# A change to a kernel

A Trainium2 kernel in raw Bass. Each change is traced through the code before it is run; then its result is given, and at the end why.

## The kernel

This version passes the check below. Parts that the changes do not touch are left out, as marked.

~~~python
import concourse.bass as bass
from concourse import mybir
from concourse.alu_op_type import AluOpType as ALU
from contextlib import ExitStack
F32 = mybir.dt.float32
F32R = mybir.dt.float32r
U32 = mybir.dt.uint32
I32 = mybir.dt.int32
ACT = mybir.ActivationFunctionType
AX = mybir.AxisListType
ds = bass.ds
P = 128
# ... lines 13 to 16 left out
NT = TOK // P
# ... lines 18 to 20 left out
TPB = NB // P
# ... lines 22 to 61 left out
def layer_norm(nc, tag, x_sb, xnT, ident, rms=None, rows=None, loads=None):
    UT = 4
    with ExitStack() as ctx:
# ... lines 65 to 166 left out
        def _(pe):
            pe.sem_inc(transposed, UT)
            pe.sem_inc(copied, UT)
            with pe.Fori(0, NT // UT) as turn:
                for j in range(UT):
# ... lines 172 to 174 left out
                    for c in range(KD):
                        ins = nc.tensor.transpose(xT[:, j, c * P:(c + 1) * P], xn[:, j, c * P:(c + 1) * P], ident[:, :])
                    ins.then_inc(transposed, 1)
def cross_attention(nc, tag, x_sb, ident, x_sel, pair_mask, ctxT, wq, wk, wv, wo, bq, bv, bo, source=None):
# ... lines 179 to 188 left out
    WARM = 24
# ... lines 190 to 228 left out
    ORDER = PROLOGUE + [op for s in range(STEPS) for op in step_ops(s)] + [("P", STEPS - 1), ("S", B - 1), ("W", B // 2 - 1)]
# ... lines 230 to 236 left out
    with ExitStack() as ctx:
# ... lines 238 to 292 left out
        def loads(sp):
            if source is not None:
                sp.dma_start(ident[:, :], source[1]).then_inc(ident_in, 16)
# ... lines 296 to 378 left out
        def _(pe):
# ... lines 380 to 390 left out
            def turn_rows(pair):
# ... lines 392 to 394 left out
                for j in range(2):
                    for c in range(KD):
                        ins = nc.tensor.transpose(score_ps[:, pair % 2, (c * 2 + j) * P:(c * 2 + j + 1) * P],
                                                  xn[:, (2 * pair + j) % UT, c * P:(c + 1) * P], ident[:, :])
# ... lines 399 to 433 left out
            def turn_maxes(op):
                dst = open_bank(op)
                pe.wait_ge(max_done, op[1] + 1)
                for c in range(KD):
                    ins = nc.tensor.transpose(dst[:, c * P:(c + 1) * P],
                                              neg_max[:, c, :, :].rearrange("p j n -> p (j n)"), ident[:, :])
# ... lines 440 to 531 left out
            for n in range(WARM):
                nc.tensor.transpose(score_ps[:, 2 + n % 2, 0:P], ident[:, :], ident[:, :])
# ... lines 534 to 828 left out
def self_attention(nc, x_sb, ident, a):
# ... lines 830 to 833 left out
    with ExitStack() as ctx:
# ... lines 835 to 933 left out
        def _(pe):
            def turn_rows(t):
                pe.wait_ge(xn_done, t + 1)
                for c in range(KD):
                    ins = nc.tensor.transpose(normed_rows()[:, c * P:(c + 1) * P], xn[:, t % 2, c * P:(c + 1) * P], ident[:, :])
# ... lines 939 to 969 left out
            def turn(t, half):
# ... lines 971 to 973 left out
                for i in range(HALF):
                    ins = nc.tensor.transpose(
                        pT_ps[:, i, :], probs[:, t % 2, half * HALF + i, :, :].rearrange("p s k -> p (s k)"),
                        ident[:, :])
# ... lines 978 to 1125 left out
def experts(nc, x_sb, ident, a):
    with ExitStack() as ctx:
# ... lines 1128 to 1141 left out
        scattered = sem("m_scattered")
        stored = [sem(f"m_stored{j}") for j in range(2)]
        with ExitStack() as inner:
            route(nc, inner, x_sb, ident, a, w1, w2, w3, rms_w, prob, slot, block_expert, slot_rows,
                  rms_in, w_in, zeroed, zero_out, scattered)
        with ExitStack() as inner:
            expert_blocks(nc, inner, ident, w1, w2, w3, rms_w, block_expert, slot_rows, slot_out,
                          w_in, scattered, stored)
# ... lines 1150 to 1178 left out
def route(nc, ctx, x_sb, ident, a, w1, w2, w3, rms_w, prob, slot, block_expert, slot_rows,
          rms_in, w_in, zeroed, zero_out, scattered):
    sb, ps, sem = alloc(nc, ctx)
    WARM = 56
# ... lines 1183 to 1215 left out
    both = sb("m_both", [P, NE, NT])
    upto = sb("m_upto", [P, NE, NT])
    before = sb("m_before", [P, NE, NT])
    count = sb("m_count", [P, NE])
    over = sb("m_over", [P, NE, NT])
    blocks = sb("m_blocks", [P, NE])
    block_end = sb("m_block_end", [P, NE])
    base = sb("m_base", [P, NE])
    place = sb("m_place", [P, NE, NT])
    mine = sb("m_mine", [P, 2, NE, NT])
    slot_f = sb("m_slot_f", [P, 2, NT])
    ended = sb("m_ended", [P, SLOT_BLOCKS, NE])
    expert_f = sb("m_expert_f", [P, SLOT_BLOCKS])
    xT_ps = ps("m_xT_ps", [P, 2, NB])
    gate_ps = ps("m_gate_ps", [P, NB])
    prefix_ps = ps("m_prefix_ps", [P, NB])
    count_ps = ps("m_count_ps", [P, NB])
    eps_done = sem("m_eps_done")
    stats_done = sem("m_stats_done")
    moments_done = sem("m_moments_done")
    mean_sq_done = sem("m_mean_sq_done")
    std_done = sem("m_std_done")
    root_done = sem("m_root_done")
    rows_done = sem("m_rows_done")
    transposed = sem("m_transposed")
    copied = sem("m_copied")
    gate_scaled_done = sem("m_gate_scaled_done")
    logits_done = sem("m_logits_done")
    gap_done = sem("m_gap_done")
    e_done = sem("m_e_done")
    before_done = sem("m_before_done")
    prefix_done = sem("m_prefix_done")
    slot_done = sem("m_slot_done")
    seq = sem("m_seq")
    block = open_block(nc, ctx, sem)
    @block.sync
    def _(sp):
        sp.dma_start(rms_w[:, :], a["m_rms_w"]).then_inc(rms_in, 16)
        sp.dma_start(gate_w[:, :, :], a["m_gate_w"]).then_inc(c_in, 16)
        sp.dma_start(const[:, :], a["m_const"]).then_inc(c_in, 16)
        sp.wait_ge(zeroed, 1)
        sp.dma_start(slot_rows.rearrange("(b p) d -> p b d", p=P),
                     zero[:, :].rearrange("p (b d) -> p b d", b=1).broadcast_to([P, SLOT_BLOCKS, D])
                     ).then_inc(zero_out, 16)
        for e in range(NE):
            for dst, src in ((w1, a["m_w1"]), (w2, a["m_w2"]), (w3, a["m_w3"])):
                sp.dma_start(dst[:, e, :, :], src[e, :, :, :]).then_inc(w_in, 16)
    @block.tensor
    def _(pe):
        def turn(pair):
            pe.wait_ge(rows_done, 2 * pair + 2)
            if pair >= 2:
                pe.wait_ge(copied, pair - 1)
            for j in range(2):
                for c in range(KD):
                    ins = nc.tensor.transpose(xT_ps[:, pair % 2, (c * 2 + j) * P:(c * 2 + j + 1) * P],
                                              rows[:, 2 * pair + j, c * P:(c + 1) * P], ident[:, :])
            ins.then_inc(transposed, 1)
        def choose(pair):
            pe.wait_ge(copied, pair + 1)
            for t in (2 * pair, 2 * pair + 1):
                for k in range(KD):
                    ins = nc.tensor.matmul(gate_ps[:, t * NE:(t + 1) * NE], xnT[:, k, t * P:(t + 1) * P],
                                           gate_scaled[:, k, :], start=k == 0, stop=k == KD - 1)
            return ins
        for n in range(WARM):
            nc.tensor.transpose(count_ps[:, 0:P], ident[:, :], ident[:, :])
        turn(0)
        turn(1)
        pe.wait_ge(gate_scaled_done, 1)
        for pair in range(PAIRS):
            ins = choose(pair)
            if pair + 2 < PAIRS:
                turn(pair + 2)
        ins.then_inc(logits_done, 1)
        pe.wait_ge(c_in, 32)
        pe.wait_ge(before_done, 1)
        nc.tensor.matmul(prefix_ps[:, 0:NE * NT], cols["rows_before"], both[:, :, :].rearrange("p e t -> p (e t)"),
                         start=True, stop=False)
        nc.tensor.matmul(prefix_ps[:, 0:NE * NT], cols["ones"], before[:, :, :].rearrange("p e t -> p (e t)"),
# ... lines 1296 to 1301 stand in the diff
        nc.scalar.activation(warm[:, :], eps[:, 0:1], ACT.Sqrt)
        act.wait_ge(rms_in, 16)
        act.wait_ge(c_in, 32)
        for k in range(KD):
            ins = nc.scalar.activation(gate_scaled[:, k, :], gate_w[:, k, :], ACT.Copy, scale=rms_w[:, k:k + 1])
        ins.then_inc(gate_scaled_done, 1)
        act.wait_ge(moments_done, 1)
        nc.scalar.activation(std[:, :], moments[:, :, 1], ACT.Sqrt, bias=eps[:, 0:1]).then_inc(std_done, 1)
        act.wait_ge(mean_sq_done, 1)
        nc.scalar.activation(root[:, :], mean_sq[:, :], ACT.Sqrt, bias=eps[:, 1:2]).then_inc(root_done, 1)
        for pair in range(PAIRS):
            act.wait_ge(transposed, pair + 1)
            nc.scalar.activation(xnT[:, :, pair * 2 * P:(pair + 1) * 2 * P],
                                 xT_ps[:, pair % 2, :].rearrange("p (c n) -> p c n", c=KD), ACT.Copy).then_inc(copied, 1)
        act.wait_ge(root_done, 1)
        nc.scalar.activation(warm[:, :], root[:, 0:1], ACT.Exp, scale=-1.0)
        act.wait_ge(gap_done, 1)
        nc.scalar.activation(expo[:, :], gap[:, :], ACT.Exp).then_inc(e_done, 1)
    @block.vector
    def _(dve):
        n = 0
        def link(ins):
            nonlocal n
            n += 1
            ins.then_inc(seq, 1)
            dve.wait_ge(seq, n)
        def over_experts(v):
            return v.rearrange("p (t e) -> p t e", e=1).broadcast_to([P, NT, NE])
        def over_tiles(v):
            return v.rearrange("p (e t) -> p e t", t=1).broadcast_to([P, NE, NT])
        def best(values, i, hot):
            link(nc.vector.tensor_reduce(top[:, i, :], values[:, :, :], AX.X, ALU.max))
            link(nc.vector.tensor_tensor(cand[:, :, :], values[:, :, :], over_experts(top[:, i, :]), ALU.is_equal))
            link(nc.vector.tensor_tensor(cand[:, :, :], cand[:, :, :], experts_all, ALU.mult))
            link(nc.vector.tensor_reduce(best_at[:, i, :], cand[:, :, :], AX.X, ALU.min))
            link(nc.vector.tensor_tensor(hot[:, :, :], experts_all, over_experts(best_at[:, i, :]), ALU.is_equal))
        experts_all = cols["experts"].rearrange("p (t e) -> p t e", t=1).broadcast_to([P, NT, NE])
        nc.vector.memset(zero[:, :], 0.0).then_inc(zeroed, 1)
        nc.vector.memset(eps[:, 0:1], LN_EPS)
        nc.vector.memset(eps[:, 1:2], RMS_EPS).then_inc(eps_done, 1)
        for t in range(NT):
            nc.vector.bn_stats(stats[:, t, :], x_sb[:, t, :]).then_inc(stats_done, 1)
        dve.wait_ge(stats_done, NT)
        for t in range(NT):
            ins = nc.vector.bn_aggr(moments[:, t, :], stats[:, t, :])
        ins.then_inc(moments_done, 1)
        dve.wait_ge(std_done, 1)
        link(nc.vector.reciprocal(rstd[:, :], std[:, :]))
        link(nc.vector.tensor_tensor(mean_sq[:, :], moments[:, :, 1], rstd[:, :], ALU.mult))
        nc.vector.tensor_tensor(mean_sq[:, :], mean_sq[:, :], rstd[:, :], ALU.mult).then_inc(mean_sq_done, 1)
        link(nc.vector.tensor_scalar(gain[:, :], rstd[:, :], 1.0, None, ALU.add))
        link(nc.vector.scalar_tensor_tensor(offset[:, :], moments[:, :, 0], -1.0, rstd[:, :], ALU.mult, ALU.mult))
        dve.wait_ge(root_done, 1)
        link(nc.vector.reciprocal(scale[:, :], root[:, :]))
        link(nc.vector.tensor_tensor(scale[:, :], scale[:, :], rstd[:, :], ALU.mult))
        for t in range(NT):
            nc.vector.tensor_scalar(rows[:, t, :], x_sb[:, t, :], moments[:, t, 0:1], scale[:, t:t + 1],
                                    ALU.subtract, ALU.mult).then_inc(rows_done, 1)
        dve.wait_ge(c_in, 32)
        dve.wait_ge(logits_done, 1)
        link(nc.vector.tensor_copy(logits[:, :, :].rearrange("p t e -> p (t e)"), gate_ps[:, 0:NT * NE]))
        best(logits, 0, first)
        link(nc.vector.scalar_tensor_tensor(logits[:, :, :], first[:, :, :], -FLT_MAX, logits[:, :, :],
                                            ALU.mult, ALU.add))
        best(logits, 1, second)
        nc.vector.tensor_tensor(gap[:, :], top[:, 1, :], top[:, 0, :], ALU.subtract).then_inc(gap_done, 1)
        link(nc.vector.tensor_tensor(both[:, :, :].rearrange("p e t -> p t e"), first[:, :, :], second[:, :, :], ALU.add))
        link(nc.vector.tensor_tensor_scan(upto[:, :, :].rearrange("p e t -> p (e t)"), cols["tile_chain"],
                                          both[:, :, :].rearrange("p e t -> p (e t)"), 0.0, ALU.mult, ALU.add))
        nc.vector.tensor_tensor(before[:, :, :], upto[:, :, :], both[:, :, :], ALU.subtract).then_inc(before_done, 1)
        dve.wait_ge(e_done, 1)
        link(nc.vector.tensor_scalar(denom[:, :], expo[:, :], 1.0, None, ALU.add))
        link(nc.vector.reciprocal(prob[:, 0, :], denom[:, :]))
        link(nc.vector.tensor_tensor(prob[:, 1, :], expo[:, :], prob[:, 0, :], ALU.mult))
        dve.wait_ge(prefix_done, 1)
        link(nc.vector.tensor_copy(count[:, :], count_ps[:, 0:NE]))
        link(nc.vector.tensor_tensor(over[:, :, :], over_tiles(count[:, :]),
                                     cols["whole_blocks"].rearrange("p (e t) -> p e t", e=1).broadcast_to([P, NE, NT]),
                                     ALU.is_gt))
        link(nc.vector.tensor_reduce(blocks[:, :], over[:, :, :], AX.X, ALU.add))
        link(nc.vector.tensor_tensor_scan(block_end[:, :], cols["ones"][:, 0:NE], blocks[:, :], 0.0, ALU.mult, ALU.add))
        link(nc.vector.tensor_tensor(base[:, :], block_end[:, :], blocks[:, :], ALU.subtract))
        link(nc.vector.tensor_scalar(base[:, :], base[:, :], float(P), None, ALU.mult))
        link(nc.vector.tensor_tensor(place[:, :, :], prefix_ps[:, 0:NE * NT].rearrange("p (e t) -> p e t", e=NE),
                                     over_tiles(base[:, :]), ALU.add))
        for i, hot in enumerate((first, second)):
            link(nc.vector.tensor_tensor(mine[:, i, :, :], place[:, :, :], hot[:, :, :].rearrange("p t e -> p e t"),
                                         ALU.mult))
            link(nc.vector.tensor_reduce(slot_f[:, i, :], mine[:, i, :, :].rearrange("p e t -> p t e"), AX.X, ALU.add))
        nc.vector.tensor_copy(slot[:, :, :], slot_f[:, :, :]).then_inc(slot_done, 1)
        link(nc.vector.tensor_tensor(
            ended[:, :, :], block_end[:, :].rearrange("p (b e) -> p b e", b=1).broadcast_to([P, SLOT_BLOCKS, NE]),
            cols["blocks"].rearrange("p (b e) -> p b e", e=1).broadcast_to([P, SLOT_BLOCKS, NE]), ALU.is_le))
        link(nc.vector.tensor_reduce(expert_f[:, :], ended[:, :, :], AX.X, ALU.add))
        link(nc.vector.tensor_scalar(expert_f[:, :], expert_f[:, :], float(NE - 1), None, ALU.min))
        nc.vector.tensor_copy(block_expert[:, :], expert_f[:, :])
        dve.wait_ge(rows_done, NT)
        for t in range(NT):
            nc.vector.tensor_scalar(x_sb[:, t, :], x_sb[:, t, :], gain[:, t:t + 1], offset[:, t:t + 1], ALU.mult, ALU.add)
    @block.gpsimd
    def _(pool):
        pool.wait_ge(zero_out, 16)
        pool.wait_ge(rows_done, NT)
        pool.wait_ge(slot_done, 1)
        for t in range(NT):
            for i in range(2):
                nc.gpsimd.indirect_dma_start(slot_rows, bass.IndirectOffsetOnAxis(ap=slot[:, i, t:t + 1], axis=0),
                                             rows[:, t, :], None).then_inc(scattered, 16)
        pool.wait_ge(scattered, 16 * 2 * NT)
def expert_blocks(nc, ctx, ident, w1, w2, w3, rms_w, block_expert, slot_rows, slot_out, w_in, scattered, stored):
    sb, ps, sem = alloc(nc, ctx)
    HN = DE // 2
    rows = sb("m_block_rows", [P, 2, D])
    yT = sb("m_yT", [P, 2, KD, P])
    gate = sb("m_gate", [P, 2, HN])
    h = sb("m_h", [P, 2, HN])
    hT = sb("m_hT", [P, EC, P])
    out = sb("m_out", [P, 2, D])
    yT_ps = ps("m_yT_ps", [P, NB])
    up_ps = ps("m_up_ps", [P, 2, NB])
    mul_ps = ps("m_mul_ps", [P, 2, NB])
    hT_ps = ps("m_hT_ps", [P, 2, NB])
    out_ps = ps("m_out_ps", [P, NB])
    rows_in = [sem(f"m_rows_in{j}") for j in range(2)]
    rows_turned = sem("m_rows_turned")
    yT_done = sem("m_yT_done")
    up_done = sem("m_up_done")
    gate_done = sem("m_gate_done")
    h_done = sem("m_h_done")
    h_turned = sem("m_h_turned")
    hT_done = sem("m_hT_done")
# ... lines 1433 to 1438 stand in the diff
    def steps(engine, step):
        for b in range(2):
            step(0, b, b)
        with engine.Fori(1, LOOPED) as pair:
            for j in range(2):
                step(pair, j, None)
        for b in range(2 * LOOPED, SLOT_BLOCKS):
            step(b // 2, b % 2, b)
    def exists(b, ahead):
        return b is None or b + ahead <= LAST
    @block.sync
    def _(sp):
        def load(first, j):
            sp.dma_start(rows[:, j, :], slot_rows.rearrange("(b p) d -> b p d", p=P)[ds(first + j, 1), :, :]
                         .rearrange("b p d -> p (b d)")).then_inc(rows_in[j], 16)
        def step(pair, j, b):
            n = pair * 2 + j
            if exists(b, 2):
                sp.wait_ge(rows_turned, n + 1)
                load(pair * 2 + 2, j)
            sp.wait_ge(out_done, n + 1)
            sp.dma_start(slot_out.rearrange("(b p) d -> b p d", p=P)[ds(n, 1), :, :].rearrange("b p d -> p (b d)"),
                         out[:, j, :]).then_inc(stored[j], 16)
        for j in range(2):
            load(0, j)
        steps(sp, step)
    @block.tensor
    def _(pe):
        def turn_rows(pair, j):
            n = pair * 2 + j
            pe.wait_ge(rows_in[j], pair * 16 + 16)
            pe.wait_ge(yT_done, n)
            for c in range(KD):
                ins = nc.tensor.transpose(yT_ps[:, c * P:(c + 1) * P], rows[:, j, c * P:(c + 1) * P], ident[:, :])
            ins.then_inc(rows_turned, 1)
        def products(pair, j):
            n = pair * 2 + j
            e = pe.value_load(block_expert[0:1, ds(n, 1)], min_val=0, max_val=NE - 1)
            pe.wait_ge(yT_done, n + 1)
            pe.wait_ge(h_done, n)
            for dst, w in ((up_ps, w1), (mul_ps, w2)):
                for half in range(2):
                    for k in range(KD):
                        ins = nc.tensor.matmul(
                            dst[:, half, 0:HN], yT[:, j, k, :],
                            w[:, ds(e, 1), k, half * HN:(half + 1) * HN].rearrange("p e n -> p (e n)"),
                            start=k == 0, stop=k == KD - 1)
            ins.then_inc(up_done, 1)
        def step(pair, j, b):
            n = pair * 2 + j
            pe.wait_ge(h_done, n + 1)
            pe.wait_ge(hT_done, n * 2)
            for c in range(EC):
                m = ELAST if c == EC - 1 else P
                ins = nc.tensor.transpose(hT_ps[0:m, c // CB, c % CB * P:(c % CB + 1) * P],
                                          h[:, :, :].rearrange("p a n -> p (a n)")[:, c * P:c * P + m], ident[:, :])
                if c in (CB - 1, EC - 1):
                    ins.then_inc(h_turned, 1)
            if exists(b, 1):
                products(pair + (1 if j else 0), 1 - j)
            if exists(b, 2):
                turn_rows(pair + 1, j)
            e = pe.value_load(block_expert[0:1, ds(n, 1)], min_val=0, max_val=NE - 1)
            pe.wait_ge(hT_done, n * 2 + 2)
            pe.wait_ge(out_done, n)
            for c in range(EC):
                m = ELAST if c == EC - 1 else P
                ins = nc.tensor.matmul(out_ps[:, 0:D], hT[0:m, c, :],
# ... lines 1507 to 1512 stand in the diff
        products(0, 0)
        steps(pe, step)
    @block.scalar
    def _(act):
        def take_rows(n, j):
            act.wait_ge(rows_turned, n + 1)
            for c in range(KD):
                ins = nc.scalar.activation(yT[:, j, c, :], yT_ps[:, c * P:(c + 1) * P], ACT.Copy, scale=rms_w[:, c:c + 1])
            ins.then_inc(yT_done, 1)
        def silu(n):
            act.wait_ge(up_done, n + 1)
            act.wait_ge(h_done, n)
            nc.scalar.activation(gate[:, :, :], up_ps[:, :, 0:HN], ACT.Silu).then_inc(gate_done, 1)
        def step(pair, j, b):
            n = pair * 2 + j
            act.wait_ge(h_turned, n * 2 + 1)
            act.wait_ge(out_made, n)
            nc.scalar.activation(hT[:, 0:CB, :].rearrange("p c n -> p (c n)"), hT_ps[:, 0, :], ACT.Copy
                                 ).then_inc(hT_done, 1)
            if exists(b, 1):
                silu(n + 1)
            if exists(b, 2):
                take_rows(n + 2, j)
        take_rows(0, 0)
        take_rows(1, 1)
        silu(0)
        steps(act, step)
    @block.vector
    def _(dve):
        def hidden(n):
            dve.wait_ge(gate_done, n + 1)
            dve.wait_ge(h_turned, n * 2)
            nc.vector.tensor_tensor(h[:, :, :], mul_ps[:, :, 0:HN], gate[:, :, :], ALU.mult).then_inc(h_done, 1)
        def step(pair, j, b):
            n = pair * 2 + j
            dve.wait_ge(h_turned, n * 2 + 2)
            dve.wait_ge(out_made, n)
            nc.vector.tensor_copy(hT[:, CB, :], hT_ps[:, 1, 0:P])
            nc.vector.tensor_copy(hT[0:ELAST, CB + 1, :], hT_ps[0:ELAST, 1, P:2 * P]).then_inc(hT_done, 1)
            if exists(b, 1):
                hidden(n + 1)
            dve.wait_ge(out_made, n + 1)
            if b is None or b > 1:
                dve.wait_ge(stored[j], pair * 16)
            nc.vector.tensor_copy(out[:, j, :], out_ps[:, 0:D]).then_inc(out_done, 1)
        hidden(0)
        steps(dve, step)
def mamba(nc, x_sb, ident, a):
    with ExitStack() as ctx:
        sb, _, outer_sem = alloc(nc, ctx)
        zs = sb("b_zs", [P, CI, TOK])
        xc = sb("b_xc", [P, 2, CI, TOK])
        xdbl = sb("b_xdbl", [R + 2 * NS, 2, TOK])
        wdt = sb("b_wdt", [R, 2, DI])
        wout = sb("b_wout", [P, CI, D])
        vecs = sb("b_vecs", [P, 2, CI, KC + 3])
        a_log = sb("b_a_log", [P, 2, CI, NS])
        b_rows = nc.dram_tensor("b_b_rows", (2, NS, TOK), F32, kind="Internal").ap()
        dir_in = outer_sem("b_dir_in")
        project(nc, x_sb, ident, a, zs, xc, xdbl, wdt, wout, vecs, a_log, b_rows, dir_in)
        recur(nc, ctx, outer_sem, x_sb, ident, zs, xc, xdbl, wdt, wout, vecs, a_log, b_rows)
def by_sequence(ap):
    return ap.rearrange("p (s l) -> p s l", l=LQ)
def project(nc, x_sb, ident, a, zs, xc, xdbl, wdt, wout, vecs, a_log, b_rows, dir_in):
    SEQ = NB // LQ
    DIR_LOADS = 9
    ROWS = R + 2 * NS
    with ExitStack() as ctx:
        sb, ps, sem = alloc(nc, ctx)
        xnT = normed(nc, ctx, "b")
        win = sb("b_win", [P, KD, 2 * DI])
        wx = sb("b_wx", [P, 2, CI, R + 2 * NS])
        xpad = sb("b_xpad", [P, 2, SEQ, PADL])
        w_in = sem("b_win_in")
        def loads(sp):
            sp.dma_start(win[:, :, :], a["b_win"]).then_inc(w_in, 16)
            sp.dma_start(wout[:, :, :], a["b_wout"]).then_inc(dir_in, 16)
            for d, tag in enumerate("fr"):
                sp.dma_start(wx[:, d, :, :], a[f"b{tag}_wx"]).then_inc(dir_in, 16)
                sp.dma_start(wdt[:, d, :], a[f"b{tag}_wdt"]).then_inc(dir_in, 16)
                sp.dma_start(vecs[:, d, :, :], a[f"b{tag}_vecs"]).then_inc(dir_in, 16)
                sp.dma_start(a_log[:, d, :, :], a[f"b{tag}_a_log"]).then_inc(dir_in, 16)
        layer_norm(nc, "ln_b", x_sb, xnT, ident, loads=loads)
# ... lines 1596 to 1703 left out
def recur(nc, ctx, outer_sem, x_sb, ident, zs, xc, xdbl, wdt, wout, vecs, a_log, b_rows):
# ... lines 1705 to 1775 left out
        by = "dve" if use[0] == "out" or use[0] == "tile" and use[2] == SUMMED else "act"
# ... lines 1777 to 1792 left out
        by, n = READ_AT[use]
# ... lines 1794 to 1807 left out
    def _(pe):
# ... lines 1809 to 1815 left out
        def turn_rows():
            own = slice(R, R + 2 * NS)
            for d in range(2):
                dst = open_bank(("rows", d))
                for t in range(NT):
                    ins = nc.tensor.transpose(dst[:, t * 2 * NS:(t + 1) * 2 * NS], xdbl[own, d, t * P:(t + 1) * P],
                                              ident[own, own])
                ins.then_inc(turn_done, 1)
        def turn(k, i):
            dst = open_bank(("tile", k, i))
            for c in range(CI):
                ins = nc.tensor.transpose(dst[:, c * P:(c + 1) * P], state[:, k % 2, c, i * P:(i + 1) * P], ident[:, :])
            ins.then_inc(turn_done, 1)
        def add_up(i, part, first=False):
            for c in range(CI):
                ins = nc.tensor.matmul(acc_ps[:, c, i * P:(i + 1) * P], part[:, c * P:(c + 1) * P], ident[:, :],
# ... lines 1832 to 2011 left out
    def _(dve):
        for d in range(2):
            for c in range(CI):
                ins = nc.vector.tensor_scalar(diag[:, d, c, :], ident[:, :], vecs[:, d, c, KC + 2:KC + 3], None, ALU.mult)
# ... lines 2016 to 2103 left out
def feed_forward(nc, x_sb, ident, a):
    TOPK = 2
    with ExitStack() as ctx:
# ... lines 2107 to 2130 left out
        layer_norm(nc, "ln_f", x_sb, xnT, ident, loads=loads)
# ... lines 2132 to 2144 left out
        out_ps = ps("f_out_ps", [P, TPB, NB])
# ... lines 2146 to 2167 left out
        def _(pe):
# ... lines 2169 to 2177 left out
            with pe.Fori(0, NBLK) as blk:
# ... lines 2179 to 2191 left out
                for c in range(CF):
                    pe.wait_ge(h_lo_done, blk * CF + c + 3)
                    for i in range(TPB):
                        rows = slice(i * P, (i + 1) * P)
                        for m, (hs, w) in enumerate(((h_hi, wo_hi), (h_hi, wo_lo), (h_lo, wo_hi))):
                            ins = nc.tensor.matmul(out_ps[:, i, 0:D], hs[:, c, rows], w[:, c, :],
# ... lines 2198 to 2224 left out
        def _(dve):
# ... lines 2226 to 2252 left out
            with dve.Fori(0, NBLK) as blk:
# ... lines 2254 to 2267 left out
                for i in range(TPB):
                    x_t = x_sb[:, ds(blk * TPB + i, 1), :].rearrange("p a d -> p (a d)")
                    nc.vector.tensor_tensor(x_t, out_ps[:, i, 0:D], x_t, ALU.add).then_inc(x_done, 1)
def program(nc, a, out):
    with ExitStack() as ctx:
        sb, ps, sem = alloc(nc, ctx)
        x_sb = sb("x", [P, NT, D])
        ident = sb("ident", [P, P])
        x_out = sem("x_out")
        def xattn(i):
            w = {k: a[f"x{i}_{k}"] for k in ("wq", "wk", "wv", "wo", "bq", "bv")}
            cross_attention(nc, f"x{i}", x_sb[:, :, :], ident, a["x_sel"], a["x_mask"], a["ctxT"],
                            bo=a["x0_bo"] if i == 0 else None, source=(a["x"], a["ident"]) if i == 0 else None, **w)
        xattn(0)
        self_attention(nc, x_sb, ident, a)
        experts(nc, x_sb, ident, a)
        xattn(1)
        mamba(nc, x_sb, ident, a)
        feed_forward(nc, x_sb, ident, a)
# ... lines 2287 to 2323 left out
def layouts(inputs):
# ... lines 2325 to 2327 left out
    arr = {"x": i["x"].reshape(TOK, D), "ident": np.eye(P, dtype=f)}
# ... lines 2329 to 2361 left out
~~~

## The check

Each version is built for the chip and then run in the instruction-level simulator with its race detector on. The run must end, and the outputs must be finite and agree with the reference within bounds. A version can fail by a data race, a semaphore race, a deadlock, NaN or inf, wrong values, a read of memory that it has not written, or a refusal by the build. The simulator fills memory that was never written with NaN and refuses most reads of bytes that still belong to an earlier tile.

## Change 1, to the kernel above

~~~diff
--- before.py
+++ after.py
@@ -1296,6 +1296,9 @@
                          start=False, stop=True)
         nc.tensor.matmul(count_ps[:, 0:NE], cols["ones"], upto[:, :, NT - 1], start=True, stop=True
                          ).then_inc(prefix_done, 1)
+        pe.wait_ge(scattered, 16 * (2 * NT - 5))
+        for n in range(WARM // 2):
+            nc.tensor.transpose(count_ps[:, 0:P], ident[:, :], ident[:, :])
     @block.scalar
     def _(act):
         act.wait_ge(eps_done, 1)
@@ -1433,6 +1436,7 @@
     out_made = sem("m_out_made")
     out_done = sem("m_out_done")
     block = open_block(nc, ctx, sem)
+    WARM = 24
     LAST = SLOT_BLOCKS - 1
     LOOPED = (SLOT_BLOCKS - 2) // 2
     CB = NB // P
@@ -1507,6 +1511,8 @@
                                        w3[0:m, ds(e, 1), c, :].rearrange("p e n -> p (e n)"),
                                        start=c == 0, stop=c == EC - 1)
             ins.then_inc(out_made, 1)
+        for n in range(WARM):
+            nc.tensor.transpose(out_ps[:, 0:P], ident[:, :], ident[:, :])
         turn_rows(0, 0)
         turn_rows(0, 1)
         pe.wait_ge(w_in, 16 * 3 * NE)
~~~

### Trace

1. The diff, in order.
 - Hunk 1, `route`, PE queue after the `prefix_done` matmul: adds `pe.wait_ge(scattered, 16 * (2 * NT - 5))`, then `WARM // 2` = 28 transposes of `ident` into `count_ps[:, 0:P]`.
 - Hunk 2, `expert_blocks`: adds the local constant `WARM = 24`.
 - Hunk 3, `expert_blocks`, PE queue before `turn_rows(0, 0)`: adds 24 transposes of `ident` into `out_ps[:, 0:P]`, with no increment.

2. Operands. `count_ps` and `out_ps` are both `[P, NB]` PSUM tensors made by the same `ps` helper. `count_ps[:, 0:P]` already takes transposes of `ident` in the old warm-up loop, so that shape and dtype pair already builds. The new `out_ps` form is identical: 128 columns by 128 partitions inside one bank. Both operands of each transpose are `ident`, filled in the first layer and only read since. Legality is settled.

3. Can the 28 transposes overwrite `count_ps` before DVE reads it? The reader is `link(nc.vector.tensor_copy(count[:, :], count_ps[:, 0:NE]))`, after `prefix_done` 1. `link` waits on `seq`, so this copy completes before the chain continues to `slot_f` and `slot_done`. Pool issues a scatter only after `pool.wait_ge(slot_done, 1)`. Any positive value of `scattered` therefore implies that the count read is finished. DVE's later read of `prefix_ps` for `place` also precedes `slot_done`, and is in another tensor. No other reader of `count_ps` follows. The wait orders the overwrite.

4. Can the new wait deadlock? The scatters need `zero_out`, `rows_done` = NT and `slot_done`. `slot_done` needs `prefix_done`, which the PE matmul just ahead of the new wait increments. The total reached is 16 * 2 * NT, above the threshold. No scatter needs the later PE transposes, so there is no cycle.

5. Which increments meet the threshold? The pool loop issues, for t = 0..NT-1 and i = 0, 1, `indirect_dma_start(...).then_inc(scattered, 16)`, with no wait between issues. NT is not printed; taking NT = 8 for illustration, there are 16 scatters and a total of 256, and the new threshold is 16 * 11 = 176. First trip: scatters 0 and 1 are issued together, contributing up to 32. Middle trip, t = 4: scatters 8 and 9 follow while earlier ones may be in flight. Last trip: scatters 14 and 15 are issued, still before the only pool wait on `scattered`.
 Does 176 mean that scatters 0..10 finished? Nothing in the loop says so. Each DMA adds its 16 as engines finish. The Trainium skill's page on DMA bandwidth and descriptors says completion is not ordered between DMAs through one engine or queue, and that with two DMAs in flight on one semaphore, a later one's early completions can fill an intermediate count. Five scatters' worth of increments are surplus, so different sets can satisfy this wait. For any such NT the threshold stays 80 below the total.

6. Is an intermediate count harmless here because PE does not read the scattered rows? For data, yes: step 3 needs only a positive count. The semaphore itself remains ambiguous, and the check names a semaphore race separately. The old `pool.wait_ge(scattered, 16 * 2 * NT)` needs every increment, so it has one meaning. Neighbouring waits are of unambiguous kinds: `c_in` waits for 32 with two loads, `w_in` for all 3 * NE loads, and `rows_in[j]` and `stored[j]` are split by parity, each next DMA gated by its predecessor's consumer. The new wait has no such gate.

7. The `out_ps` transposes. The first real writer is the c = 0 matmul with `start=True`, in the same PE queue; the skill's PSUM page says matmuls start and complete in program order, so PSUM writes land in order. DVE first reads `out_ps` after `out_made` 1, incremented by the last product, after all 24. In later trips no warm-up recurs. The bank's previous owner belongs to an earlier block; `open_block`'s exit lines are left out, so nothing is inferred from them. The warm-up adds no increments to `rows_turned` or `out_made`. `WARM` is set before the PE closure runs.

8. Weighing. The data orders for `count_ps` and `out_ps` hold, and there is no cycle. The weak place is the partial wait on `scattered`, with as many as all 2 * NT DMAs in flight at once. Whether the detector accepts one queue's increments as ordered is not printed; as the machine is described they are not. The forecast is a semaphore race at that wait.

Verdict before the run: it fails with a semaphore race (chance of passing: 22 in 100).

### Result

The version failed with a semaphore race.

~~~text
SemaphoreRace: PE (I-27455) waits for semaphore $174 m_scattered >= 432, which can be met by Pool (I-27678) (incremented it to 16), Pool (I-27681) (incremented it to 32), Pool (I-27684) (incremented it to 48), Pool (I-27687) (incremented it to 64), Pool (I-27690) (incremented it to 80), Pool (I-27693) (incremented it to 96), Pool (I-27696) (incremented it to 112), Pool (I-27699) (incremented it to 128), Pool (I-27702) (incremented it to 144), Pool (I-27705) (incremented it to 160), Pool (I-27708) (incremented it to 176), Pool (I-27711) (incremented it to 192), Pool (I-27714) (incremented it to 208), Pool (I-27717) (incremented it to 224), Pool (I-27720) (incremented it to 240), Pool (I-27723) (incremented it to 256), Pool (I-27726) (incremented it to 272), Pool (I-27729) (incremented it to 288), Pool (I-27732) (incremented it to 304), Pool (I-27735) (incremented it to 320), Pool (I-27738
~~~

## Trying a fix

Step 5 found this: PE waits for `m_scattered` >= 432, which makes NT 16 and the total 512. Pool's listed increments (cut after 320) are unordered. The repair needs a count that every scatter must supply: 512, the one Pool already uses. No other printed wait needs it.

~~~diff
--- before.py
+++ after.py
@@ -1297,5 +1297,5 @@
         nc.tensor.matmul(count_ps[:, 0:NE], cols["ones"], upto[:, :, NT - 1], start=True, stop=True
                          ).then_inc(prefix_done, 1)
-        pe.wait_ge(scattered, 16 * (2 * NT - 5))
+        pe.wait_ge(scattered, 16 * 2 * NT)
         for n in range(WARM // 2):
             nc.tensor.transpose(count_ps[:, 0:P], ident[:, :], ident[:, :])
~~~

At 512 all 32 scatters must have added their 16, so no increment is left over to stand in for another. Both warm-ups stay, and the `count_ps` read still precedes the scatters. Reaching 512 needs nothing from PE after `prefix_done`, so no cycle appears. The first warm-up now follows the last scatter instead of overlapping the final five. The remaining risk is a fault at the `out_ps` warm-up that the first one hid, which looks small. Chance of passing: 94 in 100.

The patched version passed the check.

The run confirms that waiting for the full count removes the semaphore race and that the check accepts both added warm-ups together; the patched version was not run on a chip. The patch cures the fault but gives up the overlap of the 28 transposes with the scatters still in flight; at 432 these need not have been the final five, since the scatters are not ordered. To keep an overlap, the first 27 scatters could raise a semaphore of their own, for which PE and Pool each wait in full, while Pool's wait on `scattered` falls to the 80 of the other five (not run).

## Why change 1 failed

The deciding rule: an increment that a wait does not count is safe when it is ordered after the wait, or after the increments that the wait counted. The five surplus scatters were ordered after neither. The Trainium skill's DMA page supports this: a later DMA's early increments can fill an intermediate count. Before the change, Pool's own wait left no surplus.

By the code, a chip would likely not be harmed (not run): PE reads no scattered row, and any positive count already follows DVE's copy of `count_ps`.

The trace in hindsight. The forecast was right, and step 5 decided it. Its NT = 8 and threshold 176 were a declared illustration; the surplus of 80 is the same at the real size. Step 8 left open whether the detector treats one queue's increments as ordered, and the result settles that it does not for these scatters. Step 7 set aside the unprinted `open_block` exit; the patched version keeps the 24 `out_ps` transposes, so the check accepts them. Steps 3 and 4, on the `count_ps` overwrite and the absence of a cycle, hold by the printed code; the patched run tests them only at the full count.

To carry over. When a new wait uses a partial count of a semaphore, check that every increment it leaves out is ordered after the wait or after the increments it counts, even if the waiting engine reads none of the data behind them.
